# A change to a kernel

A Trainium2 kernel in raw Bass for eight cores. Each change is traced through the code before it is run; then its result is given, and at the end why.

## The inputs

From the reference program:

~~~python
kernel_name = 'mk_sandwich_d1_jaxref_1024_da24b4'
~~~

The reference program's inputs, by name, type and shape, before any split over the cores:

~~~text
L0_attn_input_sequence: float32 [16, 4096, 1024]
L0_attn_steps_raw: float32 [256]
L0_attn_G_raw: float32 [256]
L0_attn_A_raw: float32 [256]
L0_attn_B_mat: float32 [256, 1024, 2]
L0_attn_C_mat: float32 [1024, 256, 2]
L0_attn_D_vec: float32 [1024]
L0_ffn_w1: float32 [4096, 1024]
L0_ffn_b1: float32 [4096]
L0_ffn_w2: float32 [1024, 4096]
L0_ffn_b2: float32 [1024]
~~~

## The kernel

This version passes the check below. Parts that the changes do not touch are left out, as marked.

~~~python
import numpy as np
from contextlib import ExitStack
import concourse.bass as bass
import concourse.mybir as mybir
from concourse.bass_utils import run_bass_kernel_spmd
F32 = mybir.dt.float32
BF16 = mybir.dt.bfloat16
FP8 = mybir.dt.float8e4
AF = mybir.ActivationFunctionType
ALU = mybir.AluOpType
H = 1024
P = 256
HF = 4096
# ... lines 14 to 19 stand in the diff
        self.n = 0
        self.at = {}
        self.final = False
    def did(self, *name):
        self.n += 1
        if name:
            self.at[name] = self.n
        return self.n
# ... lines 28 to 37 left out
def build_program(nc: bass.Bass, L=4096, SEQS=2):
    NCH = L // T
    NU = NCH * SEQS
# ... lines 41 to 48 left out
    d_b1 = nc.dram_tensor("b1", [HF], F32, kind="ExternalInput").ap()
# ... lines 50 to 53 left out
    s_w1 = nc.dram_tensor("scr_w1", [8, 128, 8 * 512], FP8, kind="Internal").ap()
    es = ExitStack()
    with es:
        def sb(name, shape, dt):
            return es.enter_context(nc.sbuf_tensor(name, shape, dt))
        cB = sb("cB", [128, 8 * 512], BF16)
        cC = sb("cC", [128, 4 * H], BF16)
        gab = sb("gab", [128, 4 * T], F32)
        gG = sb("gG", [128, 4 * T], F32)
        drep = sb("drep", [128, H], BF16)
        b2rep = sb("b2rep", [128, H], F32)
        a2rep = sb("a2rep", [128, H], F32)
        b1col = sb("b1col", [128, 32], F32)
        a1col = sb("a1col", [128, 32], F32)
# ... lines 68 to 71 left out
        w1r = [sb(f"w1r{r}", [128, 8 * 512], FP8) for r in range(3)]
        w2r = sb("w2r", [128, 32 * H], FP8)
        gel = sb("gel", [128, 32 * T], BF16)
        XS = sb("xs", [128, NSLOT * H], F32)
# ... lines 76 to 78 left out
        n1fm = sb("n1fm", [128, 8 * T], BF16)
        n2fm = sb("n2fm", [128, 8 * T], BF16)
        n2tm = [sb(f"n2tm{r}", [128, H], BF16) for r in range(2)]
        U = sb("u", [128, 4 * T], F32)
        ys = sb("ys", [128, 4 * T], BF16)
# ... lines 84 to 89 left out
        wst = [sb(f"wst{r}", [128, H], F32) for r in range(3)]
# ... lines 91 to 94 left out
        dlc = [sb(f"dlc{s}", [128, 4], F32) for s in range(SEQS)]
        dls = [sb(f"dls{s}", [128, 4], F32) for s in range(SEQS)]
        pce = sb("pce", [128, 4], F32)
        pse = sb("pse", [128, 4], F32)
        tt1 = sb("tt1", [128, 4], F32)
# ... lines 100 to 105 stand in the diff
        pt = [p.ap().bitcast(BF16) for p in ptf]
        def sem(name):
            return es.enter_context(nc.semaphore(name))
        pe_done = sem("pe_done")
        dve_done = sem("dve_done")
        act_done = sem("act_done")
        gp_done = sem("gp_done")
# ... lines 113 to 119 stand in the diff
        d_st = [sem(f"d_st{r}") for r in range(NSLOT)]
        d_t1 = sem("d_t1")
        d_t3 = [sem(f"d_t3{r}") for r in range(2)]
        E_, V_, A_, G_ = Tally(), Tally(), Tally(), Tally()
        stageF = gel.ap().bitcast(F32)
        bcF = w2r.ap().bitcast(F32)
# ... lines 126 to 146 stand in the diff
        PV = {"steps_raw": 0, "G_raw": 2, "A_raw": 4}
        for k, nme in enumerate(("steps", "S", "r2", "r", "rinv", "alpha", "tau", "cth", "s2th",
# ... lines 149 to 152 left out
        def pvh(nme, h):
            return pv[:, PV[nme] + h:PV[nme] + h + 1]
        def sp_program(e):
            def load_xl(v, i):
                k = 4 * v + i
                if k >= 6:
                    e.wait_ge(act_done, A_["ap", 1, (k - 2) // 4, (k - 2) % 4])
                e.dma_start(out=xl[k % 2][:, :], in_=dram_tile(d_x, v, i)).then_inc(d_xl[k % 2], 16)
            def load_xs(v, m):
                k = 4 * v + m
# ... lines 163 to 169 stand in the diff
                e.wait_ge(dve_done, V_["out", u, m])
                e.dma_start(out=dram_tile(d_out, u, m), in_=slot(u, m)).then_inc(d_st[k], 16)
# ... lines 172 to 178 stand in the diff
                    e.wait_ge(act_done, A_["wabs", back])
                src = (d_w1[j * 128:(j + 1) * 128, :] if j < 32 else
                       d_w2[(j - 32) // 4 * 128:((j - 32) // 4 + 1) * 128, (j % 4) * 1024:(j % 4 + 1) * 1024])
# ... lines 182 to 200 stand in the diff
                e.wait_ge(act_done, A_["ap", 2, v, m])
                if m == 0:
                    e.wait_ge(pe_done, E_["f1", v - 1, 31])
                e.dma_start(out=n2fm.ap().rearrange("q (k j) -> q k j", k=8)[:, :, m * 128:(m + 1) * 128],
                            in_=n2tm[m % 2][:, :], transpose=True).then_inc(d_t3[m % 2], 16)
# ... lines 206 to 208 left out
            e.dma_start(out=pool[0][4:6, 0:128], in_=d_A.rearrange("(h p) -> h p", p=128)).then_inc(d_par, 16)
# ... lines 210 to 270 stand in the diff
                store(u - 1, 2)
# ... lines 272 to 310 left out
        def gp_program(e):
# ... lines 312 to 331 left out
            e.tensor_tensor(pva("rinv"), pva("r2"), mhalf[:, :], ALU.pow).then_inc(gp_done, 1)
            G_.did("rinv")
            for m in range(4):
# ... lines 335 to 367 stand in the diff
                ln(4, u - 1, 3)
# ... lines 369 to 389 left out
        def pe_program(e):
# ... lines 391 to 415 left out
            def pump(n):
                for j in range(wn[0], min(64, wn[0] + n)):
                    e.wait_ge(*staged(j))
                    s = stage(j)
                    for h in range(2):
                        four([s[:, (4 * h + k) * 128:(4 * h + k + 1) * 128] for k in range(4)], "w", j, h)
                wn[0] = min(64, wn[0] + n)
            def t1(v, i):
                e.wait_ge(act_done, A_["ap", 1, v, i])
                eight([n1tm[:, i * H + k * 128:i * H + (k + 1) * 128] for k in range(8)], "t1", v, i)
# ... lines 426 to 435 stand in the diff
                elif v == 1:
                    e.wait_ge(dve_done, V_["mix", 0, b + 2])
                elif v >= 2:
                    e.wait_ge(act_done, A_["gelu", v - 2, 30 + b])
                    if v == 2:
                        e.wait_ge(dve_done, V_["a2rep"])
                for k in range(8):
                    mm = e.matmul(bps(v, b), cB[:, k * 512 + b * 128:k * 512 + (b + 1) * 128],
                                  n1fm[:, k * T:(k + 1) * T], start=(k == 0), stop=(k == 7))
# ... lines 445 to 460 stand in the diff
                                      ys[:, kb * T + m * 128:kb * T + (m + 1) * 128],
                                      cC[:, kb * H + ng * 512:kb * H + (ng + 1) * 512],
                                      start=(kb == 0), stop=(kb == 3))
                mm.then_inc(pe_done, 1)
                E_.did("c", v, m)
            def ffn1(u, hb):
                g = 8 * u + hb // 4
                hbq = hb % 4
                if hbq == 0:
# ... lines 470 to 486 stand in the diff
                for k in range(8):
                    mm = e.matmul(pb[hb % 2][:, :], w[:, k * 512 + hbq * 128:k * 512 + (hbq + 1) * 128],
# ... lines 489 to 494 stand in the diff
                        e.wait_ge(act_done, A_["gelu", u, 29])
                    if m >= 2:
                        e.wait_ge(dve_done, V_["evA", u, m - 2])
                    elif u + 1 < NU:
                        e.wait_ge(dve_done, V_["mix", u + 1, 2 + m])
# ... lines 500 to 503 left out
                for ng in range(2):
                    mm = e.matmul(pcm[m % 2][:, ng * 512:(ng + 1) * 512],
# ... lines 506 to 518 left out
            for ng in range(2):
                mm = e.matmul(pcm[1][:, ng * 512:(ng + 1) * 512], ys[0:1, 1024:1152], ys[0:1, ng * 512:(ng + 1) * 512],
# ... lines 521 to 523 left out
            for ng in range(2):
                mm = e.matmul(pcm[0][:, ng * 512:(ng + 1) * 512], pool[0][0:1, 128:256],
                              XS[0:1, 6 * H + ng * 512:6 * H + (ng + 1) * 512], start=True, stop=True)
            mm.then_inc(pe_done, 1)
# ... lines 528 to 530 left out
            def b_turn(t_, pbk):
                e.wait_ge(act_done, A_["b16", pbk])
# ... lines 533 to 579 stand in the diff
                    if m == 0 and hb == 20:
                        e.wait_ge(dve_done, V_["dia"])
                        e.wait_ge(act_done, A_["gelu", 0, 31])
                        for ng in range(2):
                            mm = e.matmul(pb[ng][:, :], wst[1][:, 0:128], wst[0][:, ng * 512:(ng + 1) * 512],
                                          start=True, stop=True)
                        mm.then_inc(pe_done, 1)
# ... lines 587 to 606 left out
        def act_program(e):
            wn = [0]
            def pump(n):
                for j in range(wn[0], min(64, wn[0] + n)):
# ... lines 611 to 625 stand in the diff
                        e.activation(dst, ptf[BANK.get(("w", j, h), 0)][:, :].rearrange("q (k j) -> q k j", k=4), AF.Sign,
# ... lines 627 to 637 left out
            def t1_out(v, i):
                e.wait_ge(pe_done, E_["t1", v, i])
                e.copy(n1fm.ap().rearrange("q (k j) -> q k j", k=8)[:, :, i * 128:(i + 1) * 128],
                       pt[BANK.get(("t1", v, i), 0)].rearrange("q (k j) -> q k j", k=8)).then_inc(act_done, 1)
                A_.did("evac", "t1", v, i)
            def b_out(k):
                e.wait_ge(pe_done, E_["cB", k])
                e.copy(cB.ap().rearrange("q (k j) -> q k j", k=8)[:, :, k * 128:(k + 1) * 128],
                       pt[BANK.get(("cB", k), 0)].rearrange("q (k j) -> q k j", k=8)).then_inc(act_done, 1)
                A_.did("evac", "cB", k)
# ... lines 648 to 652 left out
            def b_scale(h):
                e.wait_ge(dve_done, V_["fscale"])
                e.wait_ge(d_BC[0], 32)
                e.activation(n2fm[:, h * 2048:(h + 1) * 2048], bcF[:, h * 2048:(h + 1) * 2048], AF.Identity,
                             scale=pvh("fscale", h)).then_inc(act_done, 1)
                A_.did("b16", h)
            def apply(L_, v, m, dst, src):
                k = 4 * (L_ - 1) + m
                e.wait_ge(gp_done, G_["ln", L_, v, m])
                e.activation(dst, src, AF.Identity, scale=rsn[:, 2 * k:2 * k + 1],
                             bias=rsn[:, 2 * k + 1:2 * k + 2]).then_inc(act_done, 1)
                A_.did("ap", L_, v, m)
            def n1(v, i):
                if v >= 1:
                    e.wait_ge(dve_done, V_["mix", v - 1, i])
                apply(1, v, i, n1tm[:, i * H:(i + 1) * H], slot(0, i) if v == 0 else xl[(4 * v + i) % 2][:, :])
            def n2(v, m):
# ... lines 670 to 673 left out
                elif m >= 2:
                    e.wait_ge(pe_done, E_["t3", 0, m - 2])
                elif v == 1:
                    e.wait_ge(pe_done, E_["t3", 0, m + 2])
                apply(2, v, m, n2tm[m % 2][:, :], slot(v, m))
            def mixed(v, m):
# ... lines 680 to 689 stand in the diff
            e.wait_ge(dve_done, V_["pv"])
            e.activation(pva("steps"), pva("steps_raw"), AF.Sigmoid).then_inc(act_done, 1)
            A_.did("sig")
            e.wait_ge(pe_done, E_["drep"])
            e.copy(drep[:, :], pcm[1][:, :]).then_inc(act_done, 1)
            A_.did("drep")
            e.wait_ge(dve_done, V_["tanhin"])
            e.activation(pva("alpha"), pva("tmpb"), AF.Tanh, scale=1.0 / 1.99).then_inc(act_done, 1)
            A_.did("tanh")
            e.wait_ge(pe_done, E_["b2rep"])
            e.copy(b2rep[:, :], pcm[0][:, :]).then_inc(act_done, 1)
# ... lines 701 to 746 stand in the diff
            if NU > 2:
                n1(2, 0)
# ... lines 749 to 797 left out
        def dve_program(e):
            sn = [0]
            M, A, S = ALU.mult, ALU.add, ALU.subtract
            def after(mark):
                e.wait_ge(dve_done, mark)
            def tt(out, in0, in1, op, *name):
                if V_.n:
                    e.wait_ge(dve_done, V_.n)
                e.tensor_tensor(out, in0, in1, op).then_inc(dve_done, 1)
                return V_.did(*name)
            def ts(out, in0, s1, s2, op0, op1, *name):
                if V_.n:
                    e.wait_ge(dve_done, V_.n)
                e.tensor_scalar(out, in0, s1, s2, op0, op1).then_inc(dve_done, 1)
                return V_.did(*name)
            def cp(out, in_, *name):
                if V_.n:
                    e.wait_ge(dve_done, V_.n)
                e.tensor_copy(out, in_).then_inc(dve_done, 1)
                return V_.did(*name)
# ... lines 818 to 832 left out
            def wabs(*js):
                for j in js:
                    e.wait_ge(pe_done, E_["w", j, 1])
                    e.tensor_reduce(a2acc[:, j - 32:j - 31], stage(j), mybir.AxisListType.X, A,
                                    apply_absolute_value=True).then_inc(dve_done, 1)
                    V_.did("wabs", j)
# ... lines 839 to 854 left out
            def stats1(v, i):
                k = 4 * v + i
                if v == 0:
                    e.wait_ge(d_xs[k], 16)
                    stats(1, v, i, slot(0, i))
                else:
                    e.wait_ge(d_xl[k % 2], 16 * (k // 2 - 1))
                    stats(1, v, i, xl[k % 2])
            def n2fm_in(v, m):
                evac(n2fm.ap().rearrange("q (k j) -> q k j", k=8)[:, :, m * 128:(m + 1) * 128], "t3", v, m)
            def dterm(v, i):
                if v == 0:
                    e.wait_ge(pe_done, E_["t1", 0, i])
                elif i == 0:
                    e.wait_ge(d_t1, 64 * v)
                e.tensor_tensor(n1tm[:, i * H:(i + 1) * H], drep[:, :], n1tm[:, i * H:(i + 1) * H], M).then_inc(dve_done, 1)
                V_.did("dt", v, i)
# ... lines 872 to 875 left out
            def umul(v, b):
                e.wait_ge(pe_done, E_["bu", v, b])
                if b >= 2 or v >= 1:
                    after(V_["ys", v if b >= 2 else v - 1, (b + 2) % 4])
                hp = b % 2
                e.tensor_tensor(u1(b), bps(v, b), gab[:, hp * T:(hp + 1) * T], M).then_inc(dve_done, 1)
# ... lines 882 to 887 stand in the diff
                e.tensor_tensor_scan(u1(b), u1(b), u1(b), dlc[s][:, b:b + 1], A, ALU.bypass).then_inc(dve_done, 1)
                V_.did("sc1", v, b)
                after(V_["u", v, b])
                e.tensor_tensor_scan(u2(b), u2(b), u2(b), dls[s][:, b:b + 1], A, ALU.bypass).then_inc(dve_done, 1)
                V_.did("sc2", v, b)
                after(V_["sc1", v, b])
                e.tensor_copy(pce[:, b:b + 1], u1(b)[:, T - 1:T]).then_inc(dve_done, 1)
# ... lines 895 to 908 left out
            def carry(v):
                s = v % SEQS
                tt(tt1[:, :], cAT[:, :], pce[:, :], M)
                tt(tt2[:, :], cST[:, :], pse[:, :], M)
                tt(tt3[:, :], cAT[:, :], pse[:, :], M)
                tt(tt4[:, :], cBT[:, :], pce[:, :], M)
                tt(dlc[s][:, :], tt1[:, :], tt2[:, :], A)
                tt(dls[s][:, :], tt3[:, :], tt4[:, :], S)
            def mix(v, m):
# ... lines 918 to 925 stand in the diff
                    after(V_["out", v - 2, 2 + m])
                elif v >= 1:
                    after(V_["x1", v - 1, (2, 1, 0, 3)[m]])
                e.tensor_tensor(q[:, :], pcm[m % 2][:, :], n1tm[:, m * H:(m + 1) * H], A).then_inc(dve_done, 1)
                after(V_.did("mix", v, m))
                stats(3, v, m, q)
            def x1(v, m):
                k = 4 * v + m
                e.wait_ge(d_xs[k % NSLOT], 16 * (k // NSLOT + 1))
                e.wait_ge(act_done, A_["ap", 3, v, m])
                e.tensor_tensor(slot(v, m), slot(v, m), pool[PIX[m]][:, :], A).then_inc(dve_done, 1)
                after(V_.did("x1", v, m))
                stats(2, v, m, slot(v, m))
# ... lines 939 to 998 left out
            mul("w2cr", "w2cr", "steps")
            mul("w2cr", "w2cr", "rinv")
# ... lines 1001 to 1008 stand in the diff
            big2 = pool[1].ap()
            ms(gab[:, 0:1], 1.0)
            ms(gab[:, T:T + 1], 1.0)
            ms(gab[:, 2 * T:2 * T + 1], 0.0)
            ms(gab[:, 3 * T:3 * T + 1], 0.0)
# ... lines 1014 to 1021 stand in the diff
                t1v = big[:, 0:4 * n].rearrange("q (k h t) -> q k h t", k=2, h=2)
                t2v = big2[:, 0:4 * n].rearrange("q (k h t) -> q k h t", k=2, h=2)
                e.wait_ge(dve_done, V_.n)
                e.tensor_tensor(tt1[:, 0:2], g4[:, 1, :, w_ - 1], pva("ns2"), M).then_inc(dve_done, 1)
# ... lines 1026 to 1029 left out
                e.tensor_tensor(t2v[:, 1, :, :], g4[:, 0, :, 1:1 + n], bw.to_broadcast([128, 2, n]), M).then_inc(dve_done, 1)
                V_.did()
                after(b0)
                e.tensor_tensor(t2v[:, 0, :, :], g4[:, 1, :, 1:1 + n],
                                tt1[:, 0:2].unsqueeze(2).to_broadcast([128, 2, n]), M).then_inc(dve_done, 1)
                V_.did()
# ... lines 1036 to 1054 stand in the diff
            tt(cAT[:, 0:2], tt1[:, 0:2], tt2[:, 0:2], S)
            tt(tt1[:, 0:2], bt, a1, M)
            tt(tt2[:, 0:2], at, b1, M)
            tt(cBT[:, 0:2], tt1[:, 0:2], tt2[:, 0:2], A)
            cp(cAT[:, 2:4], cAT[:, 0:2])
# ... lines 1060 to 1143 stand in the diff
            tt(a2v[:, :, 0], a2v[:, :, 0], a2v[:, :, 1], A)
            ts(a2col[:, :], a2v[:, :, 0], 1.0 / HF, None, M, ALU.bypass)
# ... lines 1146 to 1275 left out
~~~

## The check

Each version is built for the chip and then run in the instruction-level simulator with its race detector on. The run must end, and the outputs must be finite and agree with the reference within bounds. A version can fail by a data race, a semaphore race, a deadlock, NaN or inf, wrong values, a read of memory that it has not written, or a refusal by the build. The simulator fills memory that was never written with NaN and refuses most reads of bytes that still belong to an earlier tile. The race detector takes semaphore waits and drains, with what follows from them, as order. Queue order serves between TensorE's matmuls and transposes, except in the row-tile case below; on another engine it does not order a compute instruction's write after an earlier compute instruction's read, whatever the distance. It also counts as data races, when nothing orders them, two engines on one PSUM bank and 32-partition quadrant, reads included; two matmuls from different row tiles of one tiling mode into one bank and quadrant; and two Pool instructions in which different Q7 cores both read or both write the same 16 partitions, the cores being counted from each operand's start partition. A wait on an engine's compute instruction covers its earlier compute instructions. Most reads of SBUF or PSUM bytes last written under another tensor's name are refused, padding included.

## Change 1, to the kernel above

~~~diff
--- before.py
+++ after.py
@@ -14,6 +14,7 @@
 T = 512
 EPS = 1e-5
 NSLOT = 7
+HT = 256
 SCRATCH = 1024
 class Tally:
     def __init__(self):
@@ -100,6 +101,7 @@
         tt2 = sb("tt2", [128, 4], F32)
         tt3 = sb("tt3", [128, 4], F32)
         tt4 = sb("tt4", [128, 4], F32)
+        one = [sb(f"one{k}", [128, 2], F32) for k in range(3)]
         pb = [es.enter_context(nc.psum_tensor(f"pb{r}", [128, 512], F32)) for r in range(2)]
         pcm = [es.enter_context(nc.psum_tensor(f"pc{r}", [128, 1024], F32)) for r in range(2)]
         ptf = [es.enter_context(nc.psum_tensor(f"pt{r}", [128, 512], F32)) for r in range(2)]
@@ -113,7 +115,7 @@
         d_par = sem("d_par")
         d_BC = [sem("d_B"), sem("d_C")]
         d_wst = [sem(f"d_wst{r}") for r in range(12)]
-        d_w1w = [sem(f"d_w1w{r}") for r in range(3)]
+        d_w1w = [sem(f"d_w1w{r}") for r in range(8)]
         d_w1s = [sem(f"d_w1r{r}") for r in range(3)]
         d_xl = [sem(f"d_xl{r}") for r in range(2)]
         d_xs = [sem(f"d_xs{r}") for r in range(NSLOT)]
@@ -126,21 +128,29 @@
         slots8 = XS.ap().bitcast(FP8)
         BANK = {}
         def stage(j):
+            if j < 16:
+                return stageF[:, (j % 8) * H:(j % 8 + 1) * H]
             if j < 32:
-                return stageF[:, (j % 8) * H:(j % 8 + 1) * H]
-            return wst[j % 4][:, :] if j % 4 < 3 else pool[2][:, :]
+                return bcF[:, (j % 8) * H:(j % 8 + 1) * H]
+            return wst[j % 4][:, :] if j % 4 < 3 else XS[:, 6 * H:7 * H]
         def staged(j):
             return (d_wst[j % 8], 16 * (j // 8 + 1)) if j < 32 else (d_wst[8 + j % 4], 16 * ((j - 32) // 4 + 1))
         def turned(p):
-            return slots8[:, (4 + p % 3) * 4 * H:(5 + p % 3) * 4 * H]
+            return w1r[p - 3].ap() if 3 <= p < 6 else slots8[:, (4 + p % 3) * 4 * H:(5 + p % 3) * 4 * H]
         def by_dve(j):
-            return j >= 32 and j % 2 == 0
+            return j >= 40 and j % 2 == 0
         def slot(u, m):
             k = (4 * u + m) % NSLOT
             return XS[:, k * H:(k + 1) * H]
         def dram_tile(d, u, m):
             c, s = u // SEQS, u % SEQS
             return d[s, c * T + m * 128:c * T + (m + 1) * 128, :]
+        def bhalf(h, b):
+            if h == 0:
+                return pb[b % 2][:, (b // 2) * HT:(b // 2 + 1) * HT]
+            return pcm[b % 2][:, (b // 2) * 512:(b // 2) * 512 + HT]
+        def fhalf(hb):
+            return pb[hb % 2][:, (hb // 2 % 2) * HT:(hb // 2 % 2 + 1) * HT]
         def bps(v, b):
             return pcm[b % 2][:, 0:512] if v == 1 else pb[b % 2][:, :]
         PIX = (0, 1, 0, 2)
@@ -163,7 +173,12 @@
                 if k >= NSLOT:
                     e.wait_ge(d_st[k % NSLOT], 16 * (k // NSLOT))
                 elif k >= 4:
-                    e.wait_ge(d_w1w[k - 4], 16 * len(range(k - 4, 8, 3)))
+                    e.wait_ge(pe_done, E_["f1a", 31])
+                    e.wait_ge(d_w1w[k - 4], 16)
+                    if k < 6:
+                        e.wait_ge(d_w1w[k + 2], 16)
+                    else:
+                        e.wait_ge(act_done, A_["wabs", 63])
                 e.dma_start(out=slot(v, m), in_=dram_tile(d_x, v, m)).then_inc(d_xs[k % NSLOT], 16)
             def store(u, m):
                 k = (4 * u + m) % NSLOT
@@ -172,7 +187,12 @@
             def load_w(j):
                 back = j - 8 if j < 32 else j - 4
                 if j == 35:
-                    e.wait_ge(dve_done, V_["x1", 0, 3])
+                    e.wait_ge(pe_done, E_["f1a", 11])
+                    e.wait_ge(d_w1w[2], 16)
+                elif 16 <= j < 20:
+                    e.wait_ge(act_done, A_["b16", 1])
+                elif 20 <= j < 24:
+                    e.wait_ge(pe_done, E_["cC", 3, 1])
                 elif j >= 36 and by_dve(back):
                     e.wait_ge(dve_done, V_["wabs", back])
                 elif 8 <= j < 32 or j >= 36:
@@ -182,19 +202,22 @@
                 e.dma_start(out=stage(j), in_=src).then_inc(staged(j)[0], 16)
             def keep_w1(p):
                 e.wait_ge(act_done, A_["wsgn", 4 * p + 3, 1])
-                e.dma_start(out=s_w1[p, :, :], in_=turned(p)).then_inc(d_w1w[p % 3], 16)
+                e.dma_start(out=s_w1[p, :, :], in_=turned(p)).then_inc(d_w1w[p], 16)
             def load_w1(n):
                 if n >= 8 * NU:
                     return
                 if n >= 3:
                     e.wait_ge(pe_done, E_["f1", (n - 3) // 8, ((n - 3) % 8) * 4 + 3])
+                if n < 3:
+                    e.wait_ge(pe_done, E_["f1a", 4 * n + 15])
+                    e.wait_ge(d_w1w[n + 3], 16)
                 if n < 8:
-                    e.wait_ge(d_w1w[n % 3], 16 * (n // 3 + 1))
+                    e.wait_ge(d_w1w[n], 16)
                 e.dma_start(out=w1r[n % 3][:, :], in_=s_w1[n % 8, :, :]).then_inc(d_w1s[n % 3], 16)
             def turn1(w, i):
                 e.wait_ge(act_done, A_["ap", 1, w, i])
                 if i == 0:
-                    e.wait_ge(pe_done, E_["bu", w - 1, 3])
+                    e.wait_ge(pe_done, E_["bu", w - 1, 3] if w >= 2 else E_["bu", 0, 1, 3])
                 e.dma_start(out=n1fm.ap().rearrange("q (k j) -> q k j", k=8)[:, :, i * 128:(i + 1) * 128],
                             in_=n1tm[:, i * H:(i + 1) * H], transpose=True).then_inc(d_t1, 16)
             def turn3(v, m):
@@ -210,61 +233,69 @@
             e.dma_start(out=pool[0][32:64, 0:128], in_=d_b1.rearrange("(a p) -> a p", p=128)).then_inc(d_par, 16)
             e.dma_start(out=pool[2][0:1, :], in_=d_D[None, :]).then_inc(d_par, 16)
             e.dma_start(out=XS[0:1, 6 * H:7 * H], in_=d_b2[None, :]).then_inc(d_par, 16)
-            for m in range(4):
-                load_xs(0, m)
+            load_xs(0, 0)
+            load_xs(0, 1)
+            load_w(0)
+            load_w(1)
             for h in range(2):
                 e.dma_start(out=bcF[:, h * 2048:(h + 1) * 2048],
                             in_=d_B[h * 128:(h + 1) * 128, :, :].rearrange("p h t -> p (h t)")).then_inc(d_BC[0], 16)
-            for j in range(8):
+            for j in range(2, 6):
                 load_w(j)
             e.dma_start(out=bcF[:, 4096:8192].rearrange("p (db qt) -> p db qt", db=8),
                         in_=d_C.rearrange("(db p) q t -> p db (q t)", p=128)).then_inc(d_BC[1], 16)
+            load_w(6)
+            load_w(7)
+            load_xs(0, 2)
+            load_xs(0, 3)
             for j in range(8, 32):
                 load_w(j)
                 if j % 4 == 3 and j >= 11:
                     keep_w1((j - 11) // 4)
-                if j >= 27 and j < 30:
-                    load_w1(j - 27)
-            if NU > 1:
-                load_xl(1, 0)
-                load_xl(1, 1)
-            for j in range(32, 64):
-                if j == 35:
-                    keep_w1(6)
+                if j in (20, 21):
+                    load_xl(1, j - 20)
+            load_w(32)
+            load_w(33)
+            load_w(34)
+            keep_w1(6)
+            load_w(35)
+            load_w1(0)
+            keep_w1(7)
+            load_w(36)
+            load_w1(1)
+            load_w(37)
+            load_w1(2)
+            load_w(38)
+            load_w(39)
+            turn1(1, 0)
+            turn1(1, 1)
+            load_xl(1, 2)
+            load_xl(1, 3)
+            load_xs(1, 0)
+            load_xs(1, 1)
+            for j in range(40, 64):
                 load_w(j)
-                if j == 35:
-                    keep_w1(7)
-                if j in (36, 39, 44, 49, 54, 59):
-                    load_w1((36, 39, 44, 49, 54, 59).index(j) + 3)
-                if j == 38 and NU > 1:
-                    load_xl(1, 2)
-                if j == 39 and NU > 1:
-                    load_xl(1, 3)
-                if j in (40, 41, 45, 46) and NU > 1:
-                    turn1(1, (40, 41, 45, 46).index(j))
-                if j in (45, 46, 47) and NU > 1:
-                    load_xs(1, j - 45)
-            for n in (9, 10):
+                if j in (43, 46, 49, 52, 55):
+                    load_w1((43, 46, 49, 52, 55).index(j) + 3)
+                if j in (44, 45):
+                    turn1(1, j - 42)
+            for n in range(8, 11):
                 load_w1(n)
-            if NU > 2:
-                load_xl(2, 0)
-                load_xl(2, 1)
-                load_xl(2, 2)
-                load_xl(2, 3)
-                turn1(2, 0)
-                turn1(2, 1)
-            if NU > 1:
-                turn3(1, 0)
-                turn3(1, 1)
-            if NU > 2:
-                turn1(2, 2)
-                turn1(2, 3)
-            if NU > 1:
-                turn3(1, 2)
+            load_xs(1, 2)
+            load_xl(2, 0)
+            load_xl(2, 1)
+            load_xl(2, 2)
+            load_xl(2, 3)
+            turn1(2, 0)
+            turn1(2, 1)
+            turn3(1, 0)
+            turn3(1, 1)
+            turn1(2, 2)
+            turn1(2, 3)
+            turn3(1, 2)
             store(0, 0)
-            if NU > 1:
-                load_xs(1, 3)
-                turn3(1, 3)
+            load_xs(1, 3)
+            turn3(1, 3)
             store(0, 1)
             for u in range(1, NU):
                 v, w = u + 1, u + 2
@@ -335,33 +366,30 @@
                 ln(1, 0, m)
             ln(3, 0, 0)
             ln(3, 0, 1)
+            ln(2, 0, 0)
+            ln(2, 0, 1)
+            ln(1, 1, 0)
+            ln(1, 1, 1)
             ln(3, 0, 2)
-            ln(2, 0, 0)
             ln(3, 0, 3)
-            ln(2, 0, 1)
             ln(2, 0, 2)
             ln(2, 0, 3)
-            if NU > 1:
-                for i in range(4):
-                    ln(1, 1, i)
-                ln(3, 1, 0)
-                ln(3, 1, 1)
-                ln(2, 1, 0)
-                ln(3, 1, 2)
-                ln(3, 1, 3)
-            if NU > 2:
-                ln(1, 2, 0)
-                ln(1, 2, 1)
-            if NU > 1:
-                ln(2, 1, 1)
-                ln(2, 1, 2)
+            ln(1, 1, 2)
+            ln(1, 1, 3)
+            ln(3, 1, 0)
+            ln(3, 1, 1)
+            ln(2, 1, 0)
+            ln(3, 1, 2)
+            ln(3, 1, 3)
+            ln(1, 2, 0)
+            ln(1, 2, 1)
+            ln(2, 1, 1)
+            ln(2, 1, 2)
             ln(4, 0, 0)
-            if NU > 2:
-                ln(1, 2, 2)
-                ln(1, 2, 3)
+            ln(1, 2, 2)
+            ln(1, 2, 3)
             ln(4, 0, 1)
-            if NU > 1:
-                ln(2, 1, 3)
+            ln(2, 1, 3)
             ln(4, 0, 2)
             for u in range(1, NU):
                 v, w = u + 1, u + 2
@@ -426,10 +454,19 @@
             def t3(v, m):
                 e.wait_ge(act_done, A_["ap", 2, v, m])
                 eight([n2tm[m % 2][:, k * 128:(k + 1) * 128] for k in range(8)], "t3", v, m)
+            def b_half(h, b):
+                if b == 0:
+                    e.wait_ge(act_done, A_["evac", "t1", 0, 2 * h + 1])
+                    e.wait_ge(act_done, A_["evac", "cB", 3])
+                if h == 1 and b < 2:
+                    e.wait_ge(dve_done, V_["mix", 0, b])
+                for k in range(8):
+                    mm = e.matmul(bhalf(h, b), cB[:, k * 512 + b * 128:k * 512 + (b + 1) * 128],
+                                  n1fm[:, k * T + h * HT:k * T + (h + 1) * HT], start=(k == 0), stop=(k == 7))
+                mm.then_inc(pe_done, 1)
+                E_.did("bu", 0, h, b)
             def b_group(v, b):
-                if b == 0 and v == 0:
-                    e.wait_ge(act_done, A_["evac", "t1", 0, 3])
-                elif b == 0:
+                if b == 0:
                     e.wait_ge(d_t1, 64 * v)
                 if b >= 2:
                     e.wait_ge(dve_done, V_["u", v, b - 2])
@@ -445,16 +482,20 @@
                 mm.then_inc(pe_done, 1)
                 E_.did("bu", v, b)
             def c_tile(v, m):
-                if m == 0:
+                if v == 0:
+                    e.wait_ge(dve_done, V_["ysh", m // 2, 3])
+                elif m == 0:
                     e.wait_ge(dve_done, V_["ys", v, 3])
-                if m >= 2:
+                if v >= 1 and m >= 2:
                     e.wait_ge(dve_done, V_["mix", v, m - 2])
                 elif v >= 2:
                     e.wait_ge(dve_done, V_["evA", v - 2, 2 + m])
                 elif v == 1:
                     e.wait_ge(dve_done, V_["u", 1, 2 + m])
+                elif m < 2:
+                    e.wait_ge(act_done, A_["b2rep"])
                 else:
-                    e.wait_ge(act_done, A_["b2rep"])
+                    e.wait_ge(dve_done, V_["uh", 1, m])
                 for kb in range(4):
                     for ng in range(2):
                         mm = e.matmul(pcm[m % 2][:, ng * 512:(ng + 1) * 512],
@@ -470,17 +511,11 @@
                     e.wait_ge(d_w1s[g % 3], 16 * (g // 3 + 1))
                 if hb >= 2:
                     e.wait_ge(act_done, A_["gelu", u, hb - 2])
-                elif u == 0:
-                    e.wait_ge(dve_done, V_["u", 0, 2 + hb])
                 elif u + 1 < NU:
                     e.wait_ge(dve_done, V_["u", u + 1, 2 + hb])
-                elif u >= 2:
+                else:
                     e.wait_ge(act_done, A_["gelu", u - 1, 30 + hb])
-                else:
-                    e.wait_ge(dve_done, V_["a2rep"])
-                if hb == 0 and u == 0:
-                    e.wait_ge(dve_done, V_["evac", "t3", 0, 3])
-                elif hb == 0:
+                if hb == 0:
                     e.wait_ge(d_t3[0], 32 * u)
                     e.wait_ge(d_t3[1], 32 * u)
                 w = w1r[g % 3]
@@ -489,6 +524,37 @@
                                   n2fm[:, k * T:(k + 1) * T], start=(k == 0), stop=(k == 7))
                 mm.then_inc(pe_done, 1)
                 E_.did("f1", u, hb)
+            def ffn1a(hb):
+                p, hbq = hb // 4, hb % 4
+                e.wait_ge(act_done, A_["wsgn", hb, 1])
+                if hb >= 4:
+                    e.wait_ge(act_done, A_["gelua", hb - 4])
+                else:
+                    e.wait_ge(dve_done, V_["uh", 0, hb])
+                if hb == 0:
+                    e.wait_ge(dve_done, V_["evac", "t3", 0, 1])
+                w = turned(p)
+                for k in range(8):
+                    mm = e.matmul(fhalf(hb), w[:, k * 512 + hbq * 128:k * 512 + (hbq + 1) * 128],
+                                  n2fm[:, k * T:k * T + HT], start=(k == 0), stop=(k == 7))
+                mm.then_inc(pe_done, 1)
+                E_.did("f1a", hb)
+            def ffn1b(hb):
+                g, hbq = hb // 4, hb % 4
+                if hbq == 0:
+                    e.wait_ge(d_w1s[g % 3], 16 * (g // 3 + 1))
+                if hb >= 4:
+                    e.wait_ge(act_done, A_["gelu", 0, hb - 4])
+                else:
+                    e.wait_ge(act_done, A_["gelua", 28 + hb])
+                if hb == 0:
+                    e.wait_ge(dve_done, V_["evac", "t3", 0, 3])
+                w = w1r[g % 3]
+                for k in range(8):
+                    mm = e.matmul(fhalf(hb), w[:, k * 512 + hbq * 128:k * 512 + (hbq + 1) * 128],
+                                  n2fm[:, k * T + HT:(k + 1) * T], start=(k == 0), stop=(k == 7))
+                mm.then_inc(pe_done, 1)
+                E_.did("f1", 0, hb)
             def ffn2(u, m, hb):
                 if hb == 0:
                     if m == 0:
@@ -533,47 +599,44 @@
                 eight([bview[:, pbk, hb * 128:(hb + 1) * 128, t_] for hb in range(8)], "cB", t_ * 2 + pbk)
             t1(0, 0)
             t1(0, 1)
-            b_turn(0, 0)
-            b_turn(0, 1)
-            t1(0, 2)
-            t1(0, 3)
-            b_turn(1, 0)
-            b_turn(1, 1)
-            for b in range(2):
-                b_group(0, b)
-            pump(8)
+            pump(2)
+            for k in range(4):
+                b_turn(k // 2, k % 2)
+            for b in range(4):
+                b_half(0, b)
+            pump(4)
             e.wait_ge(d_BC[1], 16)
             for kphi in range(4):
                 for h in range(2):
                     four([cview[:, 4 * h + db, (kphi % 2) * 128:(kphi % 2 + 1) * 128, kphi // 2] for db in range(4)],
                          "cC", kphi, h)
-            pump(2)
-            b_group(0, 2)
-            pump(2)
-            b_group(0, 3)
-            pump(8)
+            pump(6)
             c_tile(0, 0)
             c_tile(0, 1)
-            pump(1)
-            c_tile(0, 2)
-            pump(1)
-            c_tile(0, 3)
             pump(2)
             t3(0, 0)
-            pump(3)
             t3(0, 1)
-            pump(3)
+            pump(2)
+            t1(0, 2)
+            t1(0, 3)
+            for hb in range(32):
+                ffn1a(hb)
+                if hb < 16 or hb % 2 == 0:
+                    pump(1)
+                if hb in (17, 18, 19, 20):
+                    b_half(1, hb - 17)
+                if hb in (29, 31):
+                    c_tile(0, 2 + (29, 31).index(hb))
             t3(0, 2)
-            pump(2)
             t3(0, 3)
             for hb in range(32):
-                ffn1(0, hb)
-                pump(1)
-                if NU > 1:
-                    if hb in (15, 16, 18, 20):
-                        b_group(1, (15, 16, 18, 20).index(hb))
-                    if hb in (27, 28, 30, 31):
-                        c_tile(1, (27, 28, 30, 31).index(hb))
+                ffn1b(hb)
+                if hb % 4 != 3:
+                    pump(1)
+                if hb in (8, 9, 11, 13):
+                    b_group(1, (8, 9, 11, 13).index(hb))
+                if hb in (27, 28, 30, 31):
+                    c_tile(1, (27, 28, 30, 31).index(hb))
             for m in range(4):
                 for hb in range(32):
                     ffn2(0, m, hb)
@@ -611,15 +674,16 @@
                     for h in range(2):
                         if j < 32:
                             p, hbq = j // 4, j % 4
-                            if hbq == 0 and p >= 3 and h == 0:
-                                e.wait_ge(d_w1w[p % 3], 16 * (p // 3))
+                            if hbq == 0 and p >= 6 and h == 0:
+                                e.wait_ge(pe_done, E_["f1a", 4 * p - 21])
+                                e.wait_ge(d_w1w[p - 6], 16)
                             elif j < 12 and hbq == 0 and h == 0:
                                 e.wait_ge(pe_done, E_["b2rep"])
                             dst = turned(p).rearrange("q (k j) -> q k j", k=8)[:, 4 * h:4 * h + 4, hbq * 128:(hbq + 1) * 128]
                         else:
                             db, q = (j - 32) // 4, j % 4
                             if j == 32 and h == 0:
-                                e.wait_ge(pe_done, E_["cC", 3, 1])
+                                e.wait_ge(act_done, A_["wabs", 31])
                             dst = w2r.ap().rearrange("q (b d) -> q b d", b=32)[:, q * 8 + 4 * h:q * 8 + 4 * h + 4,
                                                                              db * 128:(db + 1) * 128]
                         e.wait_ge(pe_done, E_["w", j, h])
@@ -680,10 +744,20 @@
                 apply(3, v, m, pool[PIX[m]][:, :], pool[PIX[m]][:, :])
             def last(u, m):
                 apply(4, u, m, pool[m % 2][:, :], pool[m % 2][:, :])
+            def gelu_half(h, hb):
+                if h == 0:
+                    e.wait_ge(pe_done, E_["f1a", hb])
+                    e.wait_ge(act_done, A_["wabs", max(15, hb)])
+                else:
+                    e.wait_ge(pe_done, E_["f1", 0, hb])
+                e.activation(gel[:, hb * T + h * HT:hb * T + (h + 1) * HT], fhalf(hb), AF.Gelu, bias=b1col[:, hb:hb + 1],
+                             scale=a1col[:, hb:hb + 1]).then_inc(act_done, 1)
+                if h == 0:
+                    A_.did("gelua", hb)
+                else:
+                    A_.did("gelu", 0, hb)
             def gelu(u, hb):
                 e.wait_ge(pe_done, E_["f1", u, hb])
-                if u == 0:
-                    e.wait_ge(act_done, A_["wabs", 24 + hb // 4])
                 e.activation(gel[:, hb * T:(hb + 1) * T], pb[hb % 2][:, :], AF.Gelu, bias=b1col[:, hb:hb + 1],
                              scale=a1col[:, hb:hb + 1]).then_inc(act_done, 1)
                 A_.did("gelu", u, hb)
@@ -701,46 +775,51 @@
             A_.did("b2rep")
             n1(0, 0)
             n1(0, 1)
-            b_scale(0)
             t1_out(0, 0)
             t1_out(0, 1)
+            pump(2)
+            b_scale(0)
             b_scale(1)
-            n1(0, 2)
-            n1(0, 3)
-            b_out(0)
-            b_out(1)
-            t1_out(0, 2)
-            t1_out(0, 3)
-            b_out(2)
-            b_out(3)
-            pump(8)
+            for k in range(4):
+                b_out(k)
+            pump(4)
             for k in range(4):
                 for h in range(2):
                     c_out(k, h)
-            pump(12)
+            pump(6)
             mixed(0, 0)
             pump(1)
             mixed(0, 1)
-            pump(3)
+            pump(1)
+            n2(0, 0)
+            n2(0, 1)
+            pump(2)
+            n1(0, 2)
+            n1(0, 3)
+            t1_out(0, 2)
+            t1_out(0, 3)
+            for hb in range(32):
+                if hb < 16:
+                    pump(1)
+                gelu_half(0, hb)
+                if hb >= 16 and hb % 2 == 0:
+                    pump(1)
+                if hb in (13, 14):
+                    n1(1, hb - 13)
             mixed(0, 2)
-            n2(0, 0)
             mixed(0, 3)
-            n2(0, 1)
-            pump(3)
             n2(0, 2)
-            pump(3)
             n2(0, 3)
-            pump(2)
             for hb in range(32):
-                gelu(0, hb)
-                pump(1)
-                if NU > 1:
-                    if hb in (5, 6, 10, 11):
-                        n1(1, (5, 6, 10, 11).index(hb))
-                    if hb == 29:
-                        mixed(1, 0)
-                    if hb == 31:
-                        mixed(1, 1)
+                gelu_half(1, hb)
+                if hb % 4 != 3:
+                    pump(1)
+                if hb in (1, 2):
+                    n1(1, 1 + hb)
+                if hb == 29:
+                    mixed(1, 0)
+                if hb == 31:
+                    mixed(1, 1)
             if NU > 1:
                 mixed(1, 2)
                 mixed(1, 3)
@@ -882,6 +961,37 @@
                 V_.did("u1", v, b)
                 e.tensor_tensor(u2(b), bps(v, b), gab[:, (2 + hp) * T:(3 + hp) * T], M).then_inc(dve_done, 1)
                 V_.did("u", v, b)
+            def umul_half(h, b):
+                e.wait_ge(pe_done, E_["bu", 0, h, b])
+                if h == 1:
+                    after(V_["ysh", 0, b])
+                hp = b % 2
+                for k in range(2):
+                    e.tensor_tensor(uh(k, b), bhalf(h, b), gab[:, (2 * k + hp) * T + h * HT:(2 * k + hp) * T + (h + 1) * HT],
+                                    M).then_inc(dve_done, 1)
+                    V_.did("uh", h, b)
+            def uh(k, b):
+                return U[:, (4 * k + b) * HT:(4 * k + b + 1) * HT]
+            def tail_half(h, b):
+                hp = b % 2
+                after(V_["uh", h, b])
+                for k, (d0, pe_) in enumerate(((dlc[0], pce), (dls[0], pse))):
+                    e.tensor_tensor_scan(uh(k, b), uh(k, b), uh(k, b), (pe_ if h else d0)[:, b:b + 1], A,
+                                         ALU.bypass).then_inc(dve_done, 1)
+                    V_.did("sch", k)
+                for k, pe_ in enumerate((pce, pse)):
+                    after(V_["sch", k])
+                    e.tensor_copy(pe_[:, b:b + 1], uh(k, b)[:, HT - 1:HT]).then_inc(dve_done, 1)
+                    V_.did("peh", k)
+                for k in range(2):
+                    after(V_["peh", k])
+                    e.tensor_tensor(uh(k, b), uh(k, b), gG[:, (2 * k + hp) * T + h * HT:(2 * k + hp) * T + (h + 1) * HT],
+                                    M).then_inc(dve_done, 1)
+                    V_.did()
+                after(V_.n)
+                e.tensor_tensor(ys[:, b * T + h * HT:b * T + (h + 1) * HT], uh(0, b), uh(1, b), A).then_inc(dve_done, 1)
+                V_.did("ysh", h, b)
+                V_.at["ys", 0, b] = V_.n
             def tail(v, b):
                 s, hp = v % SEQS, b % 2
                 after(V_["u1", v, b])
@@ -918,8 +1028,6 @@
                 q = pool[PIX[m]]
                 e.wait_ge(pe_done, E_["c", v, m])
                 after(V_["dt", v, m])
-                if v == 1 and m == 3:
-                    e.wait_ge(act_done, A_["wabs", 63])
                 if m == 2:
                     after(V_["x1", v, 0])
                 elif v >= 2 and m < 2:
@@ -1001,8 +1109,6 @@
             mul("ss2", "steps", "s2th")
             ts(pva("ns2"), pva("s2th"), -1.0, None, M, ALU.bypass)
             mul("rc", "rinv", "cth")
-            stats1(0, 2)
-            stats1(0, 3)
             g4 = gab.ap().rearrange("q (k h t) -> q k h t", k=2, h=2)
             e.wait_ge(pe_done, E_["b2rep"])
             big = pool[0].ap()
@@ -1014,8 +1120,7 @@
             tt(g4[:, 0, :, 1], pva("rc"), pva("rc"), ALU.max)
             cp(g4[:, 1, :, 1], pva("rinv"))
             after(V_.n)
-            w_ = 2
-            while w_ < T:
+            def extend(w_):
                 n = min(w_ - 1, T - w_)
                 cw = g4[:, 0, :, w_ - 1:w_]
                 bw = g4[:, 1, :, w_ - 1:w_]
@@ -1036,19 +1141,61 @@
                 after(V_.n)
                 e.tensor_tensor(g4[:, :, :, w_:w_ + n], t1v, t2v, A).then_inc(dve_done, 1)
                 V_.did()
-                w_ = w_ + n
+                return w_ + n
+            tab = gG.ap().rearrange("q (k h t) -> q k h t", k=2, h=2)
             scw = pool[2].ap()
-            for h in range(2):
-                rb = pvh("r", h).to_broadcast([128, T])
-                e.tensor_tensor_scan(scw[:, h * T:(h + 1) * T], rb, rb, pvh("rinv", h), M, ALU.bypass).then_inc(dve_done, 1)
-                V_.did()
-            tab = U.ap().rearrange("q (k h t) -> q k h t", k=2, h=2)
-            for k in range(2):
-                tt(tab[:, k, :, :], g4[:, k, :, :], scw.rearrange("q (h t) -> q h t", h=2), M)
-            for k in range(2):
-                tt(tab[:, k, :, :], tab[:, k, :, :], scw.rearrange("q (h t) -> q h t", h=2), M)
+            scv = scw[:, 0:2 * HT].rearrange("q (h t) -> q h t", h=2)
+            def powers(z):
+                after(V_.n)
+                for h in range(2):
+                    rb = pvh("r", h).to_broadcast([128, HT])
+                    e.tensor_tensor_scan(scw[:, h * HT:(h + 1) * HT], rb, rb, one[2][:, h:h + 1] if z else pvh("rinv", h),
+                                         M, ALU.bypass).then_inc(dve_done, 1)
+                    V_.did()
+                cp(one[2][:, :], scv[:, :, HT - 1])
+                for k in range(2):
+                    tt(tab[:, k, :, z * HT:(z + 1) * HT], g4[:, k, :, z * HT:(z + 1) * HT], scv, M)
+                for k in range(2):
+                    tt(tab[:, k, :, z * HT:(z + 1) * HT], tab[:, k, :, z * HT:(z + 1) * HT], scv, M)
+            def weigh(z):
+                for h in range(2):
+                    Ah = gG[:, h * T + z * HT:h * T + (z + 1) * HT]
+                    Bh = gG[:, (2 + h) * T + z * HT:(2 + h) * T + (z + 1) * HT]
+                    ts(big[:, 0:HT], Ah, pvh("steps", h), None, M, ALU.bypass)
+                    ts(big2[:, 0:HT], Ah, pvh("w2cr", h), None, M, ALU.bypass)
+                    after(V_.n)
+                    e.scalar_tensor_tensor(Ah, Bh, pvh("w2cr", h), big[:, 0:HT], M, A).then_inc(dve_done, 1)
+                    V_.did()
+                    after(V_.n)
+                    e.scalar_tensor_tensor(Bh, Bh, pvh("ss2", h), big2[:, 0:HT], M, S).then_inc(dve_done, 1)
+                    V_.did()
+            w_ = 2
+            while w_ <= HT:
+                w_ = extend(w_)
+            powers(0)
+            cp(one[0][:, :], tab[:, 0, :, 1])
+            cp(one[1][:, :], tab[:, 1, :, 1])
+            weigh(0)
+            e.wait_ge(act_done, A_["drep"])
+            dterm(0, 0)
+            dterm(0, 1)
+            after(V_.n)
+            for b in range(4):
+                umul_half(0, b)
+            for b in range(4):
+                tail_half(0, b)
+            stats1(0, 2)
+            stats1(0, 3)
+            mix(0, 0)
+            mix(0, 1)
+            x1(0, 0)
+            x1(0, 1)
+            extend(w_)
+            n2fm_in(0, 0)
+            n2fm_in(0, 1)
+            powers(1)
             at, bt = tab[:, 0, :, T - 1], tab[:, 1, :, T - 1]
-            a1, b1 = tab[:, 0, :, 1], tab[:, 1, :, 1]
+            a1, b1 = one[0][:, :], one[1][:, :]
             tt(tt1[:, 0:2], at, a1, M)
             tt(tt2[:, 0:2], bt, b1, M)
             tt(tt2[:, 0:2], tt2[:, 0:2], pva("s2th"), M)
@@ -1060,84 +1207,48 @@
             cp(cBT[:, 2:4], cBT[:, 0:2])
             tt(cST[:, 0:2], cBT[:, 0:2], pva("s2th"), M)
             cp(cST[:, 2:4], cST[:, 0:2])
-            for h in range(2):
-                Ah, Bh = tab[:, 0, h, :], tab[:, 1, h, :]
-                G1h, G2h = gG[:, h * T:(h + 1) * T], gG[:, (2 + h) * T:(3 + h) * T]
-                ts(big[:, 0:T], Ah, pvh("steps", h), None, M, ALU.bypass)
-                after(V_.n)
-                e.scalar_tensor_tensor(G1h, Bh, pvh("w2cr", h), big[:, 0:T], M, A).then_inc(dve_done, 1)
-                V_.did()
-                ts(big2[:, 0:T], Ah, pvh("w2cr", h), None, M, ALU.bypass)
-                after(V_.n)
-                e.scalar_tensor_tensor(G2h, Bh, pvh("ss2", h), big2[:, 0:T], M, S).then_inc(dve_done, 1)
-                V_.did()
-            e.wait_ge(act_done, A_["drep"])
-            for i in range(4):
-                dterm(0, i)
+            weigh(1)
+            dterm(0, 2)
+            dterm(0, 3)
             after(V_.n)
-            umul(0, 0)
-            umul(0, 1)
-            tail(0, 0)
-            umul(0, 2)
-            tail(0, 1)
-            umul(0, 3)
-            tail(0, 2)
-            tail(0, 3)
-            mix(0, 0)
-            mix(0, 1)
-            x1(0, 0)
+            for b in range(4):
+                umul_half(1, b)
+                tail_half(1, b)
+            carry(0)
+            stats1(1, 0)
+            stats1(1, 1)
             mix(0, 2)
-            x1(0, 1)
             mix(0, 3)
             x1(0, 2)
             x1(0, 3)
-            carry(0)
-            for m in range(4):
-                n2fm_in(0, m)
-            if NU > 1:
-                stats1(1, 0)
-                stats1(1, 1)
-            wabs(32, 34)
-            if NU > 1:
-                stats1(1, 2)
-            wabs(36)
-            if NU > 1:
-                stats1(1, 3)
-            wabs(38, 40)
-            wabs(42)
-            if NU > 1:
-                for i in range(4):
-                    dterm(1, i)
-                umul(1, 0)
-            wabs(44)
-            if NU > 1:
-                umul(1, 1)
-            wabs(46)
-            if NU > 1:
-                tail(1, 0)
-                umul(1, 2)
-            wabs(48, 50)
-            if NU > 1:
-                tail(1, 1)
-                umul(1, 3)
+            n2fm_in(0, 2)
+            n2fm_in(0, 3)
+            stats1(1, 2)
+            stats1(1, 3)
+            wabs(40, 42)
+            for i in range(4):
+                dterm(1, i)
+            wabs(44, 46)
+            umul(1, 0)
+            umul(1, 1)
+            tail(1, 0)
+            wabs(48)
+            umul(1, 2)
+            tail(1, 1)
+            wabs(50)
+            umul(1, 3)
+            tail(1, 2)
             wabs(52)
-            if NU > 1:
-                tail(1, 2)
-            wabs(54)
-            if NU > 1:
-                tail(1, 3)
-                carry(1)
-            wabs(56, 58)
-            if NU > 1:
-                mix(1, 0)
+            tail(1, 3)
+            carry(1)
+            wabs(54, 56, 58)
+            mix(1, 0)
             wabs(60)
-            if NU > 1:
-                mix(1, 1)
+            mix(1, 1)
             wabs(62)
-            if NU > 1:
-                x1(1, 0)
-                mix(1, 2)
-                mix(1, 3)
+            x1(1, 0)
+            mix(1, 2)
+            mix(1, 3)
             e.wait_ge(act_done, A_["wabs", 63])
             a2v = a2acc.ap().rearrange("q (d c) -> q d c", c=4)
             tt(a2v[:, :, 0:2], a2v[:, :, 0:2], a2v[:, :, 2:4], A)
~~~

### Trace

1. The hunks, in order.
- `HT = 256`; a new tensor `one` (3 × 8 bytes per partition); `d_w1w` grows from 3 to 8 semaphores.
- `stage(j)`: 0–15 stay in `gel`, 16–31 move to `bcF` (`w2r`), j%4==3 above 32 moves to XS slot 6. `turned(p)`: p 3–5 use `w1r`. `by_dve` starts at 40.
- `bhalf` and `fhalf`: half-width PSUM outputs in `pb` and `pcm`.
- SP: `load_xs`, `load_w`, `keep_w1`, `load_w1` and `turn1` get new waits; the issue order is rewritten.
- Pool: the `ln` order changes.
- PE: `b_half`, `ffn1a` and `ffn1b` are new; `c_tile` waits and the main order change.
- ACT: `gelu_half`, new waits in `pump`, new order.
- DVE: `umul_half`, `tail_half`, `extend`, `powers`, `weigh`, new order.

2. `one`, `stage` and `turned`. `one[2]` is written by `cp(one[2][:, :], scv[:, :, HT - 1])` in `powers(0)` before `powers(1)` reads it. `one[0]` and `one[1]` are copied before `weigh(0)` overwrites `tab`. All keep their own tensor names. Slots 4–6 hold p = 0–2 and later p = 6, 7; ACT waits `E_["f1a", 4 * p - 21]` (3 for p=6, 7 for p=7) and `d_w1w[p - 6]`. Those close the reuse. `load_w1(0)` overwrites `w1r[0]` (p=3) after f1a 15 and `d_w1w[3]`, which closes that one too.

3. `load_w` for 16–31. The data areas are sound: 16–19 overwrite B after `A_["b16", 1]`, and 20–23 overwrite C after `E_["cC", 3, 1]`. Does the semaphore stay sound? `d_wst[0]` serves j = 0, 8, 16 and 24, and PE waits 32 for j=8. In the old code load 16 waited wabs 8. Now SP at load 16 has passed load 15's wait on wabs 7 and `keep_w1(1)`'s wsgn 7; b16(1) precedes ACT's `pump(4)`, so it covers even less. None of these follows PE's wait for load 8. Load 16 can therefore raise `d_wst[0]` while load 8 is in flight, and 32 could be met by loads 0 and 16. The Trainium skill states that two DMAs do not complete in issue order and warns against two in flight on one semaphore. This stands as a semaphore hazard.

4. `bhalf(0, b)`. `pb[r]` is `[128, 512]` F32, 2 KiB per partition, one whole bank.
- b=0 is `pb[0][:, 0:256]`, b=2 is `pb[0][:, 256:512]`; b=1 and b=3 share `pb[1]`.

PE runs `for b in range(4): b_half(0, b)`. In `b_half` the waits at h=0 are only under `if b == 0` (t1 evacuation, cB evacuation). b=2 waits for nothing on DVE. DVE runs `umul_half(0, 0)`: `e.wait_ge(pe_done, E_["bu", 0, h, b])`, satisfied by bu(0,0,0), then reads `bhalf(0, 0)`.

Is the DVE read of `pb[0]` ordered with PE's write for b=2? PE's later signal bu(0,0,2) is not what the read waits for. DVE's earlier printed waits in this path are `b2rep` on PE and `drep` on ACT, both before the half groups. `after(V_.n)` covers only DVE. Nothing puts the read after that matmul, and nothing puts the matmul after the read. The columns are disjoint, but bank and quadrants are equal. The PSUM page of the Trainium skill says disjoint columns of one bank still collide. The check counts such a pair as a data race.

5. `bhalf(1, b)` uses `(b // 2) * 512` in `pcm`, so b=0 and b=2 are in different banks. The four groups have four banks. The fault in step 4 is confined to h=0.

6. `fhalf(hb)`: hb=0 is `pb[0][:, 0:256]`, hb=2 is `pb[0][:, 256:512]`, hb=4 the first half again. `ffn1a(2)` waits wsgn(2,1), long done, and `V_["uh", 0, 2]`. ACT's `gelu_half(0, 0)` waits f1a 0 and wabs 15, then reads `pb[0]`. No wait joins gelua 0 to f1a 2; the `pump(1)` calls between could at most tie PE to ACT evacuations of j=16, which ACT performs before gelua 0. Middle trip: `ffn1a(16)` waits gelua 12, while gelua 14 reads the same bank `pb[0]`. The fault repeats through the FFN, in `ffn1b` as well.

7. Progress. ACT at hb=13 runs `gelu_half(0, 13)`, then `n1(1, 0)`, whose `apply` waits `G_["ln", 1, 1, 0]`. That layer norm takes its statistics from DVE's `stats1(1, 0)`; the body of `ln` is left out, but the data come from nowhere else. DVE reaches `stats1(1, 0)` only after all `umul_half(1, b)`. `umul_half(1, 1)` waits bu(0,1,1), issued by PE at hb=18, after `ffn1a(18)`, which waits `A_["gelua", hb - 4]` = gelua 14. ACT issues gelua 14 after `n1(1, 0)`. The circle is ACT → Pool → DVE → PE → ACT. It hangs on every schedule, provided the run gets that far.

8. Counts elsewhere.
- PE pumps 2+4+6+2+2 = 16, then 24 in `ffn1a` (16 plus 8 even), then 24 in `ffn1b`: 64. ACT has 2+4+6+1+1+2 = 16, 24, 24: the same.
- `wabs(max(15, hb))` at hb=0 protects all of `gel`, since j 0–15 are already pumped.
- `load_w(35)` waits f1a 11 and `d_w1w[2]`, so slot 6 is free.
- `load_w1(0)` waits f1a 15, which needs gelua 11, ahead of the blocked point.

These counts close.

9. Ranking. The `pb[0]` conflict of step 4 is met at the first half of the first chunk: `b_half(0, 2)` against `umul_half(0, 0)`, unordered on every schedule, and repeated in step 6. The hang of step 7 is equally certain but lies behind it, around hb=13 to 18 of `ffn1a`. The semaphore hazard of step 3 falls near the same early time as the bank conflict. A detector that goes by order should report the bank conflict before the engines stall, so the forecast is a data race, with the hang as the next candidate.

Verdict before the run: it fails with a data race (chance of passing: 3 in 100).

### Result

The version failed with a data race.

~~~text
PsumBankConflict: PSUM bank conflict (core 0): DVE READ(pb0) and the earlier PE WRITE(pb0) both use PSUM bank 0, partitions 0-31, and nothing orders them: the earlier instruction is PE instruction #94 and engine DVE is only synchronized with PE instructions through #78.
Prior Instruction I-160 :  PE Matmult out=[dt.float32@pb0_set+256:[[512, 128], [1, 256]]] in=[dt.bfloat16@n1fm_set+3584:[[4096, 128], [1, 256]], dt.bfloat16@cB_set+3840:[[4096, 128], [1, 128]]] start_tensor_calc=False stop_tensor_calc=True tile_size=(128, 128) tile_position=(0, 0)  update:S[pe_done]++1
Current Instruction I-11651 : DVE TensorTensor out=[dt.float32@u_set:[[2048, 128], [1, 256]]] in=[dt.float32@pb0_set:[[512, 128], [1, 256]], dt.float32@gab_set:[[2048, 128], [1, 256]]] op=AluOpType.mult  update:S[dve_done]++1
~~~

## Trying a fix

Step 4 found this fault: DVE's `umul_half(0, 0)` reads `pb0` while PE instruction #94, `b_half(0, 2)`, writes `pb0_set+256`; DVE is synchronized only through #78. The h=0 groups need four banks, free in `pcm`. The faults of steps 3, 6 and 7 are mended too.

~~~diff
--- before.py
+++ after.py
@@ -147,9 +147,7 @@
             return d[s, c * T + m * 128:c * T + (m + 1) * 128, :]
         def bhalf(h, b):
-            if h == 0:
-                return pb[b % 2][:, (b // 2) * HT:(b // 2 + 1) * HT]
             return pcm[b % 2][:, (b // 2) * 512:(b // 2) * 512 + HT]
         def fhalf(hb):
-            return pb[hb % 2][:, (hb // 2 % 2) * HT:(hb // 2 % 2 + 1) * HT]
+            return pb[hb % 2][:, 0:HT]
         def bps(v, b):
             return pcm[b % 2][:, 0:512] if v == 1 else pb[b % 2][:, :]
@@ -190,8 +188,4 @@
                     e.wait_ge(pe_done, E_["f1a", 11])
                     e.wait_ge(d_w1w[2], 16)
-                elif 16 <= j < 20:
-                    e.wait_ge(act_done, A_["b16", 1])
-                elif 20 <= j < 24:
-                    e.wait_ge(pe_done, E_["cC", 3, 1])
                 elif j >= 36 and by_dve(back):
                     e.wait_ge(dve_done, V_["wabs", back])
@@ -528,6 +522,6 @@
                 p, hbq = hb // 4, hb % 4
                 e.wait_ge(act_done, A_["wsgn", hb, 1])
-                if hb >= 4:
-                    e.wait_ge(act_done, A_["gelua", hb - 4])
+                if hb >= 2:
+                    e.wait_ge(act_done, A_["gelua", hb - 2])
                 else:
                     e.wait_ge(dve_done, V_["uh", 0, hb])
@@ -544,8 +538,8 @@
                 if hbq == 0:
                     e.wait_ge(d_w1s[g % 3], 16 * (g // 3 + 1))
-                if hb >= 4:
-                    e.wait_ge(act_done, A_["gelu", 0, hb - 4])
+                if hb >= 2:
+                    e.wait_ge(act_done, A_["gelu", 0, hb - 2])
                 else:
-                    e.wait_ge(act_done, A_["gelua", 28 + hb])
+                    e.wait_ge(act_done, A_["gelua", 30 + hb])
                 if hb == 0:
                     e.wait_ge(dve_done, V_["evac", "t3", 0, 3])
@@ -805,6 +799,6 @@
                 if hb >= 16 and hb % 2 == 0:
                     pump(1)
-                if hb in (13, 14):
-                    n1(1, hb - 13)
+                if hb in (25, 26):
+                    n1(1, hb - 25)
             mixed(0, 2)
             mixed(0, 3)
~~~

The four h=0 groups get four banks, emptied before `evac cB 3` and read before `ysh 0 3`. Each `pb` bank is rewritten only after its gelu. Loads 16 to 23 follow `wabs` j-8, which also covers the B and C reads. `n1(1, 0)` now follows gelua 25, while `bu 0 1 3` needs only gelua 18, so the circle opens. The remaining risk is a second fault in left-out waits of `ln`, `stats` or `tail`; it weighs moderately. Chance of passing: 70 in 100.

The patched version passed the check.

The run confirms that the patched order passes; it was not run on a chip. The patch cures the bank conflict. "need four banks" is too strong: a wait of `b_half(0, 2)` and `b_half(0, 3)` on `V_["uh", 0, b - 2]` is another place to mend. Given up are FFN writes four halves ahead, early loads 16 to 23 and the early `n1(1, 0)`. The hunks for steps 3, 6 and 7 were not tested alone.

## Why change 1 failed

The rule, from the check and the PSUM page of the Trainium skill, is that bank and 32-partition quadrant count, not columns: a matmul group and another engine's read in one bank need a wait between them.

Before the change `b_group` had `if b >= 2: e.wait_ge(dve_done, V_["u", v, b - 2])`, which put each later write into a bank after DVE's reads of it.

A chip would be harmed where the two overlap in time: the PSUM page measured `PSUM_COLLISION` and wrong reads even at disjoint columns (this kernel: not run).

The trace in hindsight. The forecast was right. Step 4 decided it and named the exact pair.

Two statements are false. Step 1 counts `keep_w1` among the functions that get new waits, but its wait on `A_["wsgn", 4 * p + 3, 1]` is unchanged and only the semaphore it raises differs; nothing rests on that. The other is in step 4: "DVE's earlier printed waits in this path are `b2rep` on PE and `drep` on ACT". `dterm(0, 0)` and `dterm(0, 1)` also wait for `E_["t1", 0, i]` on PE; those precede the half groups, so the finding stands.

Step 6's remark on `pump` ties rests on the left-out body of `four`; step 7 rests partly on the left-out `ln`.

The failing run settles only the `pb` conflict in `b_half`; the faults of steps 3, 6 and 7 were never reported by a run. The patched version passes with all of them mended at once: loads 16 to 23 wait for `wabs` of j-8, each FFN half from `hb` 2 on waits for the gelu of `hb - 2` (the first two of `ffn1b` for gelua 30 and 31), and `n1(1, 0)` and `n1(1, 1)` stand at hb 25 and 26. That agrees with those steps but proves none of them separately.

To carry over. When a change packs two matmul groups into halves of one PSUM bank, check that a wait orders each later group's write and the other engine's read of the earlier half, whichever comes first, since disjoint columns do not separate them.
